# TensorE program of a two-layer recurrent kernel: the second layer's output projection and the end of each batch trip

A Trainium2 kernel in raw Bass, reviewed for correctness before it was run.

## The reference

~~~python
import numpy as np
import jax
import jax.numpy as jnp
def _softmax(x, axis=-1):
    return jax.nn.softmax(x, axis=axis)
def _gelu(x):
    return jax.nn.gelu(x, approximate=True)
def _silu(x):
    return jax.nn.silu(x)
def _sigmoid(x):
    return jax.nn.sigmoid(x)
def _layernorm(x, axis=-1, eps=1e-05):
    m = jnp.mean(x, axis=axis, keepdims=True)
    v = jnp.var(x, axis=axis, keepdims=True)
    return (x - m) / jnp.sqrt(v + eps)
def _scatter_add(tgt, idx, src, axis=0):
    return tgt.at[idx].add(src)
def _segment_sum(src, seg, n):
    return jax.ops.segment_sum(src, seg, n)
kernel_name = 'mk_recurrent_d2_jaxref_r8_b9d7a4'
def setup_inputs(seed: int=0):
    np.random.seed(seed)
    _w = jnp.asarray
    def _L0_attn_setup():
        import jax, jax.numpy as jnp
        import numpy as np
        B, S, DM = (2, 256, 256)
        H, KVH, HD = (16, 4, 128)
        REP = H // KVH
        ROPE_BASE = 10000.0
        EPS = 1e-06
        def _rope_tables(seq_len, dim):
            inv_freq = 1.0 / ROPE_BASE ** (jnp.arange(0, dim, 2, dtype=jnp.float32) / dim)
            t = jnp.arange(seq_len, dtype=jnp.float32)
            freqs = jnp.outer(t, inv_freq)
            emb = jnp.concatenate([freqs, freqs], -1)
            return (jnp.cos(emb), jnp.sin(emb))
        def _rotate_half(x):
            d = x.shape[-1] // 2
            return jnp.concatenate([-x[..., d:], x[..., :d]], axis=-1)
        key = jax.random.key(seed)
        k0, k1, k2, k3, k4 = jax.random.split(key, 5)
        w = lambda k, o, i: jax.random.normal(k, (o, i), jnp.float32) * (1.0 / np.sqrt(i))
        return {'x': jax.random.normal(k0, (B, S, DM), jnp.float32), 'Wq': w(k1, H * HD, DM), 'Wk': w(k2, KVH * HD, DM), 'Wv': w(k3, KVH * HD, DM), 'Wo': w(k4, DM, H * HD)}
    _L0_attn_in = _L0_attn_setup()
    def _L0_ffn_setup():
        import jax, jax.numpy as jnp
        import numpy as np
        TOP_K = 2
        key = jax.random.key(seed)
        ks = jax.random.split(key, 6)
        B, S, H, F, E = (1, 256, 256, 176, 8)
        Fs = 2 * F
        std = jnp.float32(0.02)
        return {'hidden_states': jax.random.normal(ks[0], (B, S, H), jnp.float32), 'gate_weight': jax.random.normal(ks[1], (E, H), jnp.float32) * std, 'gate_up_weights': jax.random.normal(ks[2], (E, 2 * F, H), jnp.float32) * std, 'down_weights': jax.random.normal(ks[3], (E, H, F), jnp.float32) * std, 'shared_gate_up': jax.random.normal(ks[4], (2 * Fs, H), jnp.float32) * std, 'shared_down': jax.random.normal(ks[5], (H, Fs), jnp.float32) * std}
    _L0_ffn_in = _L0_ffn_setup()
    def _L1_attn_setup():
        import jax, jax.numpy as jnp
        import numpy as np
        B, L, DM = (2, 256, 256)
        H, P, N = (32, 64, 64)
        D_INNER = H * P
        PROJ = 2 * D_INNER + 2 * H * N + H
        EPS = 1e-05
        key = jax.random.key(seed)
        k0, k1, k2 = jax.random.split(key, 3)
        return {'x': jax.random.normal(k0, (B, L, DM), jnp.float32), 'W_in': jax.random.normal(k1, (PROJ, DM), jnp.float32) * DM ** (-0.5), 'W_out': jax.random.normal(k2, (DM, D_INNER), jnp.float32) * D_INNER ** (-0.5), 'gamma': jnp.ones((D_INNER,), jnp.float32), 'beta': jnp.zeros((D_INNER,), jnp.float32), 'D': jnp.ones((H, P), jnp.float32)}
    _L1_attn_in = _L1_attn_setup()
    def _L1_ffn_setup():
        import jax, jax.numpy as jnp
        import numpy as np
        DIM = 256
        HID = 704
        ZERO_POINT = 128.0
        def _qlinear(x, wq, scale):
            W = (wq.astype(jnp.float32) - ZERO_POINT) * scale[:, None]
            return jnp.einsum('bsd,hd->bsh', x, W)
        key = jax.random.key(seed)
        ks = jax.random.split(key, 7)
        B, S = (4, 256)
        sg = jax.random.uniform(ks[1], (HID,)) * (0.02 / np.sqrt(DIM)) + 0.0001
        su = jax.random.uniform(ks[3], (HID,)) * (0.02 / np.sqrt(DIM)) + 0.0001
        sd = jax.random.uniform(ks[5], (DIM,)) * (0.02 / np.sqrt(HID)) + 0.0001
        return {'x': jax.random.normal(ks[0], (B, S, DIM), dtype=jnp.float32), 'wq_gate': jax.random.randint(ks[2], (HID, DIM), 0, 32, dtype=jnp.int32), 's_gate': sg, 'wq_up': jax.random.randint(ks[4], (HID, DIM), 0, 32, dtype=jnp.int32), 's_up': su, 'wq_down': jax.random.randint(ks[6], (DIM, HID), 0, 32, dtype=jnp.int32), 's_down': sd}
    _L1_ffn_in = _L1_ffn_setup()
    _d = {'L0_attn_x': _L0_attn_in['x'], 'L0_attn_Wq': _L0_attn_in['Wq'], 'L0_attn_Wk': _L0_attn_in['Wk'], 'L0_attn_Wv': _L0_attn_in['Wv'], 'L0_attn_Wo': _L0_attn_in['Wo'], 'L0_ffn_gate_weight': _L0_ffn_in['gate_weight'], 'L0_ffn_gate_up_weights': _L0_ffn_in['gate_up_weights'], 'L0_ffn_down_weights': _L0_ffn_in['down_weights'], 'L0_ffn_shared_gate_up': _L0_ffn_in['shared_gate_up'], 'L0_ffn_shared_down': _L0_ffn_in['shared_down'], 'L1_attn_W_in': _L1_attn_in['W_in'], 'L1_attn_W_out': _L1_attn_in['W_out'], 'L1_attn_gamma': _L1_attn_in['gamma'], 'L1_attn_beta': _L1_attn_in['beta'], 'L1_attn_D': _L1_attn_in['D'], 'L1_ffn_wq_gate': _L1_ffn_in['wq_gate'], 'L1_ffn_s_gate': _L1_ffn_in['s_gate'], 'L1_ffn_wq_up': _L1_ffn_in['wq_up'], 'L1_ffn_s_up': _L1_ffn_in['s_up'], 'L1_ffn_wq_down': _L1_ffn_in['wq_down'], 'L1_ffn_s_down': _L1_ffn_in['s_down']}
    _x0 = _d['L0_attn_x']
    _d['L0_attn_x'] = jax.random.normal(jax.random.fold_in(jax.random.key(seed), 1), (2, 1024, 256), dtype=_x0.dtype)
    del _x0
    return _d
def reference(L0_attn_x, L0_attn_Wq, L0_attn_Wk, L0_attn_Wv, L0_attn_Wo, L0_ffn_gate_weight, L0_ffn_gate_up_weights, L0_ffn_down_weights, L0_ffn_shared_gate_up, L0_ffn_shared_down, L1_attn_W_in, L1_attn_W_out, L1_attn_gamma, L1_attn_beta, L1_attn_D, L1_ffn_wq_gate, L1_ffn_s_gate, L1_ffn_wq_up, L1_ffn_s_up, L1_ffn_wq_down, L1_ffn_s_down):
    def _L0_attn_ref(x, Wq, Wk, Wv, Wo):
        import jax, jax.numpy as jnp
        import numpy as np
        B, S, DM = (2, 256, 256)
        H, KVH, HD = (16, 4, 128)
        REP = H // KVH
        ROPE_BASE = 10000.0
        EPS = 1e-06
        def _rope_tables(seq_len, dim):
            inv_freq = 1.0 / ROPE_BASE ** (jnp.arange(0, dim, 2, dtype=jnp.float32) / dim)
            t = jnp.arange(seq_len, dtype=jnp.float32)
            freqs = jnp.outer(t, inv_freq)
            emb = jnp.concatenate([freqs, freqs], -1)
            return (jnp.cos(emb), jnp.sin(emb))
        def _rotate_half(x):
            d = x.shape[-1] // 2
            return jnp.concatenate([-x[..., d:], x[..., :d]], axis=-1)
        bsz, seq_len, _ = x.shape
        q = (x @ Wq.T).reshape(bsz, seq_len, H, HD).transpose(0, 2, 1, 3)
        k = (x @ Wk.T).reshape(bsz, seq_len, KVH, HD).transpose(0, 2, 1, 3)
        v = (x @ Wv.T).reshape(bsz, seq_len, KVH, HD).transpose(0, 2, 1, 3)
        cos, sin = _rope_tables(seq_len, HD)
        cos, sin = (cos[None, None], sin[None, None])
        q = q * cos + _rotate_half(q) * sin
        k = k * cos + _rotate_half(k) * sin
        k = jnp.repeat(k, REP, axis=1)
        v = jnp.repeat(v, REP, axis=1)
        qf = jax.nn.elu(q) + 1.0
        kf = jax.nn.elu(k) + 1.0
        qf_t = qf.transpose(2, 0, 1, 3)
        kf_t = kf.transpose(2, 0, 1, 3)
        v_t = v.transpose(2, 0, 1, 3)
        def step(carry, inp):
            state, z = carry
            q_s, k_s, v_s = inp
            state = state + k_s[..., :, None] * v_s[..., None, :]
            z = z + k_s
            num = jnp.einsum('bhe,bhed->bhd', q_s, state)
            den = jnp.einsum('bhe,bhe->bh', q_s, z)[..., None] + EPS
            return ((state, z), num / den)
        init = (jnp.zeros((bsz, H, HD, HD), x.dtype), jnp.zeros((bsz, H, HD), x.dtype))
        _, out = jax.lax.scan(step, init, (qf_t, kf_t, v_t))
        out = out.transpose(1, 0, 2, 3).reshape(bsz, seq_len, H * HD)
        return out @ Wo.T
    def _L0_ffn_ref(hidden_states, gate_weight, gate_up_weights, down_weights, shared_gate_up, shared_down):
        import jax, jax.numpy as jnp
        import numpy as np
        TOP_K = 2
        B, S, H = hidden_states.shape
        E, twoF, _ = gate_up_weights.shape
        F = twoF // 2
        T = B * S
        x = hidden_states.reshape(T, H)
        logits = x @ gate_weight.T
        scores = jax.nn.softmax(logits, axis=-1)
        topk_w, topk_idx = jax.lax.top_k(scores, TOP_K)
        combine = jnp.zeros((T, E), x.dtype).at[jnp.arange(T)[:, None], topk_idx].add(topk_w)
        gu = jnp.einsum('th,efh->tef', x, gate_up_weights)
        act = jax.nn.silu(gu[..., :F]) * gu[..., F:]
        y = jnp.einsum('tef,te,ehf->th', act, combine, down_weights)
        Fs = shared_gate_up.shape[0] // 2
        sgu = x @ shared_gate_up.T
        sact = jax.nn.silu(sgu[:, :Fs]) * sgu[:, Fs:]
        y = y + sact @ shared_down.T
        return y.reshape(B, S, H)
    def _L1_attn_ref(x, W_in, W_out, gamma, beta, D):
        import jax, jax.numpy as jnp
        import numpy as np
        B, L, DM = (2, 256, 256)
        H, P, N = (32, 64, 64)
        D_INNER = H * P
        PROJ = 2 * D_INNER + 2 * H * N + H
        EPS = 1e-05
        Bz, Lz, _ = x.shape
        zxbca = x @ W_in.T
        x_t, z_t, b_t, c_t, a_log = jnp.split(zxbca, [D_INNER, 2 * D_INNER, 2 * D_INNER + H * N, 2 * D_INNER + 2 * H * N], axis=-1)
        x_t = x_t.reshape(Bz, Lz, H, P)
        b_t = b_t.reshape(Bz, Lz, H, N)
        c_t = c_t.reshape(Bz, Lz, H, N)
        decay = jnp.exp(-jnp.exp(a_log))
        def step(states, inp):
            xt, bt, ct, dec = inp
            states = states * dec[:, :, None, None] + xt[..., None] * bt[:, :, None, :]
            yt = jnp.einsum('bhpn,bhn->bhp', states, ct) + xt * D
            return (states, yt)
        init = jnp.zeros((Bz, H, P, N), x.dtype)
        xs = (jnp.moveaxis(x_t, 1, 0), jnp.moveaxis(b_t, 1, 0), jnp.moveaxis(c_t, 1, 0), jnp.moveaxis(decay, 1, 0))
        _, ys = jax.lax.scan(step, init, xs)
        y = jnp.moveaxis(ys, 0, 1).reshape(Bz, Lz, D_INNER)
        y = y * jax.nn.silu(z_t)
        mu = y.mean(-1, keepdims=True)
        var = y.var(-1, keepdims=True)
        y = (y - mu) * jax.lax.rsqrt(var + EPS) * gamma + beta
        return y @ W_out.T
    def _L1_ffn_ref(x, wq_gate, s_gate, wq_up, s_up, wq_down, s_down):
        import jax, jax.numpy as jnp
        import numpy as np
        DIM = 256
        HID = 704
        ZERO_POINT = 128.0
        def _qlinear(x, wq, scale):
            W = (wq.astype(jnp.float32) - ZERO_POINT) * scale[:, None]
            return jnp.einsum('bsd,hd->bsh', x, W)
        gate = _qlinear(x, wq_gate, s_gate)
        gate = jax.nn.silu(gate)
        up = _qlinear(x, wq_up, s_up)
        return _qlinear(gate * up, wq_down, s_down)
    x = L0_attn_x
    xn = _layernorm(x, axis=-1)
    s = _L0_attn_ref(xn, L0_attn_Wq, L0_attn_Wk, L0_attn_Wv, L0_attn_Wo)
    g = _silu(_L0_ffn_ref(xn, L0_ffn_gate_weight, L0_ffn_gate_up_weights, L0_ffn_down_weights, L0_ffn_shared_gate_up, L0_ffn_shared_down))
    x = x + s * g
    xn = _layernorm(x, axis=-1)
    s = _L1_attn_ref(xn, L1_attn_W_in, L1_attn_W_out, L1_attn_gamma, L1_attn_beta, L1_attn_D)
    g = _silu(_L1_ffn_ref(xn, L1_ffn_wq_gate, L1_ffn_s_gate, L1_ffn_wq_up, L1_ffn_s_up, L1_ffn_wq_down, L1_ffn_s_down))
    x = x + s * g
    return x
_drawn_inputs = setup_inputs
def setup_inputs(seed=0):
    import zlib
    import numpy as np
    out = dict(_drawn_inputs(seed))
    spreads = {'L1_attn_gamma': (1.0, 0.6), 'L1_attn_beta': (0.0, 0.8), 'L1_attn_D': (1.0, 0.6)}
    factors = {'L0_attn_Wq': 8.0,
     'L0_attn_Wk': 8.0,
     'L0_attn_Wv': 8.0,
     'L0_attn_Wo': 8.0,
     'L0_ffn_gate_weight': 8.0,
     'L0_ffn_gate_up_weights': 8.0,
     'L0_ffn_down_weights': 8.0,
     'L0_ffn_shared_gate_up': 8.0,
     'L0_ffn_shared_down': 8.0,
     'L1_attn_W_in': 8.0,
     'L1_attn_W_out': 8.0,
     'L1_ffn_s_gate': 8.0,
     'L1_ffn_s_up': 8.0,
     'L1_ffn_s_down': 8.0}
    for name, (base, spread) in spreads.items():
        noise = np.random.default_rng([zlib.crc32(name.encode()), seed]).standard_normal(out[name].shape)
        drawn = base * np.exp(spread * noise) if base else spread * noise
        out[name] = jnp.asarray(drawn.astype(out[name].dtype))
    for name, factor in factors.items():
        out[name] = (out[name] * factor).astype(out[name].dtype)
    return out
~~~

## The kernel before

This version failed with a data race:

~~~text
PsumBankConflict: PSUM bank conflict (core 0): DVE READ(ps) and the earlier PE WRITE(ps) both use PSUM bank 4, partitions 0-31, and nothing orders them: the earlier instruction is PE instruction #4108 and engine DVE is only synchronized with PE instructions through #4106. Two engines may not access one 2048-byte PSUM bank within the same 32-partition quadrant at the same time, reads included and whether or not their bytes overlap (here partitions 0-127 on PE and 0-127 on DVE): the bank is one single-ported RAM per partition and the hardware does not arbitrate. On trn2 the NEFF runs to completion and NRT reports TRAINIUM_NC_ERROR_TYPE_PSUM_COLLISION (NRT_EXEC_COMPLETED_WITH_ERR, code 1004), a colliding read can return corrupted data and a colliding Activation or DVE write is mostly dropped; measured for every pairing of a PE write, an Activation read or write and a DVE read or write in one block, clean across quadrants and across banks. Order the two with a semaphore wait, or put them on different banks. (neuron-cc's scheduler fences such pairs, in a pass concourse does not run; Tile serializes the accesses to each PSUM bank.)
Prior Instruction I-7581 :  PE Matmult out=[dt.float32@ps_set+2304:[[4096, 128], [1, 256]]] in=[dt.float32@affine_set+256:[[512, 128], [1, 256]], dt.float32@ones_set:[[128, 128], [1, 128]]] start_tensor_calc=True stop_tensor_calc=True tile_size=(128, 128) tile_position=(0, 0)  update:S[affine_mm]++1
[cut]
~~~

Parts that the change does not touch are left out, as marked.

~~~python
from contextlib import ExitStack
import numpy as np
import concourse.bass as bass
from concourse import mybir
P = 128
F32 = mybir.dt.float32
F32R = mybir.dt.float32r
I32 = mybir.dt.int32
ALU = mybir.AluOpType
ACT = mybir.ActivationFunctionType
AX = mybir.AxisListType
B = 2
T = 1024
DM = 256
KT = DM // P
NC = T // P
HALF = 512
INNER = 2048
NT = INNER // P
KVH, REP = 4, 4
ROT = REP + 1
QKV = (REP + 2) * P
NE = 8
FE = 176
SHARED = 2 * FE
NF0 = 14
EXPERT_TILES = NE * FE // P
F0 = tuple(range(EXPERT_TILES, NF0)) + tuple(range(EXPERT_TILES))
SHARED_TILES = NF0 - EXPERT_TILES
HID = 704
NF1 = 6
NF = NF0 + NF1
FW = KT * 2 * P + DM
HP = 16
XZBC = 4 * P
YSLOTS = 3
STATES = NC - 1
SUFFIX = 8
SH = 32
LN_EPS = 1e-5
DEN_EPS = 1e-6
ZERO_POINT = 128.0
SPLITS = ((0, 0), (0, 1), (1, 0))
PHASES = 5
CONSTS = 9
RAWS = KVH + HP
PARTS = 3
# ... lines 48 to 58 left out
COMB_LOADS = [sum(len(expert_rows(t)) for t in range(k, EXPERT_TILES, 2)) for k in range(2)]
# ... lines 60 to 66 left out
def build(nc, a):
    with ExitStack() as ctx:
        events = {}
        def event(name, owner, credit=16):
            e = Event(ctx.enter_context(nc.semaphore(name)), credit)
            events.setdefault(owner, []).append(e)
            return e
        def sem(name):
            return ctx.enter_context(nc.semaphore(name))
        def fixed(name, shape, dt=F32):
            return ctx.enter_context(nc.sbuf_tensor(name, shape, dt))
# ... lines 78 to 106 left out
        def group():
            made = ExitStack()
            def shared(name, shape, dt=F32):
                return made.enter_context(nc.sbuf_tensor(name, shape, dt))
# ... lines 111 to 119 left out
        ctx.enter_context(nc.sbuf_tensor("fw_raw_place", [P, 2 * FW], F32))
# ... lines 121 to 144 left out
        ctx.enter_context(nc.sbuf_tensor("y_place", [P, NC * INNER], F32))
# ... lines 146 to 206 left out
        ps = ctx.enter_context(nc.psum_tensor("ps", [P, 8, 512], F32))
        comb_dram = nc.dram_tensor("comb_dram", (NE, T), F32, kind="Internal").ap()
        dec_dram = nc.dram_tensor("dec_dram", (3, SH, T), F32, kind="Internal").ap()
# ... lines 210 to 449 left out
        def _(pe):
# ... lines 451 to 489 left out
            def out_proj0(b):
# ... lines 491 to 512 left out
                ln_transposes((b * 2 + 1) * NC + NC - 1, 1)
            def out_proj1(b):
                last = 2 * HP * (b + 1) - 1
                if b == 0:
# ... lines 517 to 551 left out
            for b in range(0, B):
# ... lines 553 to 594 left out
                    u = 2 * n + hf
                    pe.wait_ge(a_vT.sem, a_vT.done(u))
                    pe.wait_ge(a_kv.sem, a_kv.done(2 * u - 1))
                    for c in range(4):
                        mm = nc.tensor.transpose(ps[:, 7, c * P:(c + 1) * P], vT[:, c * P:(c + 1) * P], ident4[:, 0:P])
                    mm.then_inc(a_trv.sem, 1)
                def k_turn(n, hf):
                    u = 2 * n + hf
                    pe.wait_ge(a_qk.sem, a_qk.done(u * ROT))
                    pe.wait_ge(a_kv.sem, a_kv.done(2 * u))
                    for c in range(4):
                        mm = nc.tensor.transpose(ps[:, 7, c * P:(c + 1) * P], kT[:, (4 * hf + c) * P:(4 * hf + c + 1) * P], ident4[:, 0:P])
                    mm.then_inc(a_trk.sem, 1)
                def att_score(n, c):
                    m = n * NC + c
                    if c % 4 == 0:
                        pe.wait_ge(a_qk.sem, a_qk.done((2 * n + c // 4) * ROT + ROT - 1))
                    pe.wait_ge(a_mt.sem, a_mt.done(m - 2))
                    nc.tensor.matmul(ps[:, 2 + c % 2, :], kT[:, c * P:(c + 1) * P], qT[:, :, c * P:(c + 1) * P],
                                     start=True, stop=True).then_inc(a_sc.sem, 1)
                def att_update(n, c):
                    m = n * NC + c
                    if c % 4 == 0:
                        pe.wait_ge(a_kv.sem, a_kv.done(2 * (2 * n + c // 4) + 1))
                    if c == NC - 1:
                        return
                    pe.wait_ge(a_st.sem, a_st.done(m - 1))
                    nc.tensor.matmul(ps[:, 6, 0:P + 1], k_tok[:, c, :], v_tok[:, c, :], start=True, stop=True).then_inc(a_up.sem, 1)
                def att_numerator(n, c):
                    m = n * NC + c
                    pe.wait_ge(a_mt.sem, a_mt.done(m))
                    pe.wait_ge(a_st.sem, a_st.done(m - 1))
                    pe.wait_ge(a_out.sem, a_out.done(m - 1))
                    for h in range(REP):
                        out = ps[:, 4 + h // 2, (h % 2) * (P + 1):(h % 2 + 1) * (P + 1)]
                        nc.tensor.matmul(out, mt[:, c % 2, h * P:(h + 1) * P], v_tok[:, c, :], start=True, stop=False)
                        mm = nc.tensor.matmul(out, qT[:, h, c * P:(c + 1) * P], att_state[:, c % 2, :], start=False, stop=True)
                    mm.then_inc(a_nd.sem, 1)
                def att_head(i, last):
                    n = b * KVH + i
                    for hf in range(2):
                        q_ahead, kv_ahead = not last or hf == 0, not last
                        nxt = (n + hf, i + hf, 1 - hf)
                        turn = (n + hf, 1 - hf)
                        c = 4 * hf
                        att_score(n, c + 1)
                        if q_ahead:
                            att_project(*nxt, 2)
                        att_update(n, c)
                        att_numerator(n, c)
                        if q_ahead:
                            v_turn(*turn)
                            att_project(*nxt, 3)
                        att_score(n, c + 2)
                        if q_ahead:
                            att_project(*nxt, 4)
                        att_update(n, c + 1)
                        att_numerator(n, c + 1)
                        if q_ahead:
                            k_turn(*turn)
                            att_project(*nxt, 5)
                        att_score(n, c + 3)
                        att_update(n, c + 2)
                        att_numerator(n, c + 2)
                        if kv_ahead:
                            att_project(n + 1, i + 1, hf, 0)
                        att_update(n, c + 3)
                        att_numerator(n, c + 3)
                        if kv_ahead:
                            att_project(n + 1, i + 1, hf, 1)
                        if q_ahead:
                            att_score(n + hf, (c + 4) % NC)
                pe.wait_ge(a_clear, b + 1)
                for t in range(REP + 2):
                    att_project(b * KVH, 0, 0, t)
                v_turn(b * KVH, 0)
                att_project(b * KVH, 0, 1, 0)
                k_turn(b * KVH, 0)
                att_project(b * KVH, 0, 1, 1)
                att_score(b * KVH, 0)
                for i in range(0, KVH - 1):
                    att_head(i, False)
                att_head(KVH - 1, True)
                end_phase(pe, b, 2)
                pe.wait_ge(w_out_in, 16 * (2 * b + 1))
                out_proj0(b)
                end_phase(pe, b, 3)
                for hf in range(2):
                    mm = three_passes(ps[:, 2 + hf, :], lambda l, k: w_dec[l][:, k, :],
                                      lambda r, k: xnT[r][:, k, hf * HALF:(hf + 1) * HALF])
                mm.then_inc(s_loga.sem, 1)
                gate_up(b, NF0, 0)
                pe.wait_ge(s_dec.sem, s_dec.done(b))
                gate_up(b, NF0, 1)
                for u in range(2 * NF1):
                    k = (u + 2) // 2
                    if u + 2 < 2 * NF1:
                        gate_up(b, NF0 + k, u % 2, together=(k == NF1 - 1))
                    down(b, NF0 + u // 2, u % 2, u < 2, u >= 2 * NF1 - 2, rows=(64 if u >= 2 * NF1 - 2 else P))
                def ssm_weights(h):
                    pe.wait_ge(w_hi.sem, w_hi.done(split_ssm(b, h)))
                    pe.wait_ge(w_split.sem, w_split.done(split_ssm(b, h)))
                def project(bank, part, u):
                    hf, w = u % 2, u // 2 % 2
                    return three_passes(ps[:, bank, :], lambda l, k: w_in[w][l][:, k, part * P:(part + 1) * P],
                                        lambda r, k: xnT[r][:, k, hf * HALF:(hf + 1) * HALF])
                def turn(bank, src):
                    for j in range(4):
                        mm = nc.tensor.transpose(ps[:, bank, j * P:(j + 1) * P], src[:, j * P:(j + 1) * P], ident4[:, 0:P])
                    return mm
                def project_x(u):
                    if u % 2 == 0:
                        ssm_weights(u // 2 - b * HP)
                    pe.wait_ge(s_xtok.sem, s_xtok.done(u - 1))
                    project(2, 0, u).then_inc(s_px.sem, 1)
                def project_c(u):
                    pe.wait_ge(s_cp.sem, s_cp.done(u - 1))
                    project(1, 3, u).then_inc(s_pc.sem, 1)
                def project_b(u):
                    pe.wait_ge(s_btok.sem, s_btok.done(u - 1))
                    project(0, 2, u).then_inc(s_pb.sem, 1)
                def project_z(u):
                    pe.wait_ge(s_z.sem, s_z.done(u - 1))
                    project(3, 1, u).then_inc(s_pz.sem, 1)
                def x_turn(u):
                    pe.wait_ge(s_x.sem, s_x.done(u))
                    turn(2, xT[:, u % 2, :]).then_inc(s_trx.sem, 1)
                def b_turn(u):
                    pe.wait_ge(s_bw.sem, s_bw.done(u))
                    turn(0, bTw[:]).then_inc(s_trb.sem, 1)
                def unit_scores(u):
                    pe.wait_ge(s_c.sem, s_c.done(u))
                    pe.wait_ge(s_b.sem, s_b.done(u))
                    pe.wait_ge(s_mt.sem, s_mt.done(2 * u - 1))
                    for j in range(4):
                        toks = slice(j * P, (j + 1) * P)
                        for h in range(2):
                            q = slice(64 * h, 64 * h + 64)
                            mm = nc.tensor.matmul(ps[:, 4 + h, toks], bT[q, toks], cT[q, toks], start=True, stop=True)
                    mm.then_inc(s_sc.sem, 1)
                def unit_updates(u):
                    pe.wait_ge(s_btok.sem, s_btok.done(u))
                    pe.wait_ge(s_xtok.sem, s_xtok.done(u))
                    pe.wait_ge(s_st.sem, s_st.done(state_index(u - 1, 3)))
                    for j in range(4 - u % 2):
                        mm = nc.tensor.matmul(ps[:, 7, j * P:(j + 1) * P], b_tok[:, j, :], x_tok[:, j, :], start=True, stop=True)
                    mm.then_inc(s_up.sem, 1)
                def unit_intra(u):
                    pe.wait_ge(s_xtok.sem, s_xtok.done(u))
                    pe.wait_ge(s_mt.sem, s_mt.done(2 * u + 1))
                    pe.wait_ge(s_yg.sem, s_yg.done(u - 1))
                    for j in range(4):
                        toks = slice(j * P, (j + 1) * P)
                        for h in range(2):
                            q = slice(64 * h, 64 * h + 64)
                            mm = nc.tensor.matmul(ps[q, 6, toks], x_tok[:, j, q], mt1[:, h, toks], start=True, stop=(u % 2 == 0 and j == 0),
                                                  skip_group_check=True)
                    mm.then_inc(s_i.sem, 1)
                def unit_from_states(u):
                    pe.wait_ge(s_cp.sem, s_cp.done(u))
                    for j in range(4):
                        c = 4 * (u % 2) + j
                        if c == 0:
                            continue
                        pe.wait_ge(s_st.sem, s_st.done(state_index(u, j - 1)))
                        mm = nc.tensor.matmul(ps[:, 6, j * P:(j + 1) * P], ssm_state[:, c - 1, :], cTp[:, j * P:(j + 1) * P], start=False, stop=True,
                                              skip_group_check=True)
                    mm.then_inc(s_y.sem, 1)
                def ssm_unit(u):
                    ahead = u < 2 * HP * (b + 1) - 1
                    if ahead:
                        project_x(u + 1)
                        project_b(u + 1)
                        x_turn(u + 1)
                    unit_intra(u)
                    if not ahead:
                        project_z(u)
                        unit_from_states(u)
                        return
                    project_c(u + 1)
                    b_turn(u + 1)
                    unit_from_states(u)
                    project_z(u)
                    unit_scores(u + 1)
                    unit_updates(u + 1)
                u = 2 * b * HP
                for hf in range(2):
                    pe.wait_ge(f_hid.sem, f_hid.done(2 * (b * NF + NF - 1) + hf))
                project_x(u)
                project_b(u)
                project_c(u)
                x_turn(u)
                b_turn(u)
                for hf in range(2):
                    pe.wait_ge(f_sum.sem, f_sum.done(2 * b + hf))
                unit_scores(u)
                unit_updates(u)
                for u in range(2 * b * HP, 2 * (b + 1) * HP):
                    ssm_unit(u)
                out_proj1(b)
                out_proj1(b)
                end_phase(pe, b, 4)
        @block.scalar
        def _(act):
            start(act, "act")
            def split_hi(hi, raw):
                nc.scalar.activation(hi, raw, ACT.Copy).then_inc(w_hi.sem, 1)
            def ln_std_of(n, slot):
                act.wait_ge(ln_var.sem, ln_var.done(n))
                nc.scalar.activation(ln_sd[:, slot, :], ln_mv[:, slot, 1:2], ACT.Sqrt, bias=eps[:, 0:1]).then_inc(ln_std.sem, 1)
            def ln_hi_of(n, c, s):
                act.wait_ge(ln_tr.sem, ln_tr.done(n))
                nc.scalar.activation(xnT[0][:, :, bass.ds(c * P, P)], ps[:, 6 + s, 0:DM].rearrange("p (k c) -> p k c", k=KT),
                                     ACT.Copy).then_inc(ln_hi.sem, 1)
            def silu(b, k, hf, scale=1.0, rows=P):
                u = 2 * (b * NF + k) + hf
                act.wait_ge(f_gu.sem, f_gu.done(u))
                act.wait_ge(f_hid.sem, f_hid.done(u - 2))
                nc.scalar.activation(silu_g[0:rows, hf, :], ps[0:rows, 2 * hf, :], ACT.Silu, scale=scale).then_inc(f_silu.sem, 1)
            def hidden_hi(b, k, hf, scale=1.0, rows=P):
                u = 2 * (b * NF + k) + hf
                act.wait_ge(f_hid.sem, f_hid.done(u))
                act.wait_ge(f_dn.sem, f_dn.done(u - 2))
                nc.scalar.activation(hidT[0][0:rows, hf, :], hid[0:rows, hf, :], ACT.Copy, scale=scale).then_inc(f_hi.sem, 1)
            def weights_hi(b, k, part, raw, bias=0.0):
                n = b * NF + k
                act.wait_ge(fw_in[k % 2], 16 * (n // 2 + 1))
                if part == 0:
                    act.wait_ge(f_gu.sem, f_gu.done(2 * (n - 2) + 1))
                    nc.scalar.activation(fw[k % 2][0][:, 0:KT * 2 * P], raw[:, 0:KT * 2 * P], ACT.Copy, bias=bias).then_inc(f_wgh.sem, 1)
                else:
                    act.wait_ge(f_dn.sem, f_dn.done(2 * (n - 2) + 1))
                    nc.scalar.activation(fw[k % 2][0][:, KT * 2 * P:FW], raw[:, KT * 2 * P:FW], ACT.Copy, bias=bias).then_inc(f_wdh.sem, 1)
            def weights_hi0(b, k, part):
                weights_hi(b, k, part, fw_raw[:, k % 2, :])
            def weights_hi1(b, k, part):
                weights_hi(b, NF0 + k, part, fw_raw[:, k % 2, :].bitcast(I32), -ZERO_POINT)
            def out_proj0(b):
                def turned(c, s, between):
                    n = b * NC + c
                    act.wait_ge(o_mm.sem, o_mm.done(n - 2))
                    for q in range(4):
                        if q == 2:
                            between()
                        act.wait_ge(o_tr.sem, o_tr.done(4 * n + q))
                        nc.scalar.activation(yT[:, s, 4 * q:4 * q + 4, :].rearrange("p t c -> p (t c)"), ps[:, q, :],
                                             ACT.Copy).then_inc(o_yT.sem, 1)
                def step(c, s, last=False):
                    n1 = (b * 2 + 1) * NC + c - 1
                    def root():
                        if c > 0:
                            ln_std_of(n1, 1 - s)
                    if last:
                        root()
                    else:
                        turned(c + 1, 1 - s, root)
                    if c > 0:
                        ln_hi_of(n1, c - 1, 1 - s)
                turned(0, 0, lambda: None)
                for c in range(NC - 1):
                    step(c, c % 2)
                weights_hi1(b, 0, 0)
                weights_hi1(b, 0, 1)
                step(NC - 1, 1, last=True)
                ln_std_of((b * 2 + 1) * NC + NC - 1, 1)
                ln_hi_of((b * 2 + 1) * NC + NC - 1, NC - 1, 1)
            def out_proj1(b, z_silu, y_square):
                def w_hi_of(t):
                    if t == 0:
                        act.wait_ge(s_pz.sem, s_pz.done(2 * HP * (b + 1) - 1))
                    nc.scalar.activation(wo[0][:, t, :], w_out[:, t, :], ACT.Copy).then_inc(p_wh.sem, 1)
                def y_hi(hf, t):
                    n = (2 * b + hf) * NT + t
                    act.wait_ge(p_mm.sem, p_mm.done(n - YSLOTS))
                    act.wait_ge(s_out.sem, s_out.done(2 * (b * HP + t) + hf))
                    nc.scalar.activation(ys[0][:, n % YSLOTS, :], yt[:, t, hf * HALF:(hf + 1) * HALF], ACT.Copy,
                                         scale=gamma_beta[:, t, 0:1]).then_inc(p_yh.sem, 1)
                def inner_std():
                    act.wait_ge(p_var.sem, p_var.done(b))
                    nc.scalar.activation(in_sd[:], in_var[:], ACT.Sqrt, bias=eps[:, 0:1]).then_inc(p_std.sem, 1)
                def mean_shift(c):
                    n = b * NC + c
                    act.wait_ge(p_nm.sem, p_nm.done(b))
                    act.wait_ge(p_base.sem, p_base.done(3 * (n - 2) + 2))
                    nc.scalar.activation(shift[:, c % 2, :], affine[:, 0, :], ACT.Copy, scale=in_nm[:, c:c + 1]).then_inc(p_shift.sem, 1)
                def gate_scaled(c):
                    n = b * NC + c
                    act.wait_ge(p_base.sem, p_base.done(3 * n + 1))
                    nc.scalar.activation(gate[:, c, :], gate[:, c, :], ACT.Copy, scale=in_rs[:, c:c + 1]).then_inc(p_gate.sem, 1)
                last = 2 * HP * (b + 1) - 1
                for t in range(2):
                    y_hi(0, t)
                z_silu(last)
                act.wait_ge(w_out_in, 16 * (2 * b + 2))
                for hf in range(2):
                    for t in range(NT):
                        if hf == 0:
                            w_hi_of(t)
                        if hf == 1 or t >= 2:
                            y_hi(hf, t)
                        if hf == 0 and t == 1:
                            y_square(last)
                            if b == 0:
                                act.wait_ge(affine_mm, 1)
                                nc.scalar.activation(affine[:].rearrange("p x d -> p (x d)"), ps[:, 4, :], ACT.Copy).then_inc(affine_copy, 1)
                        if hf == 0 and t == 8:
                            inner_std()
                        c = (NT * hf + t - 9) // 2
                        if t % 2 == 1 and 0 <= c < NC:
                            mean_shift(c)
                        if t % 2 == 1 and 2 <= c < NC + 2:
                            gate_scaled(c - 2)
            act.wait_ge(consts_in, 16 * CONSTS)
            nc.scalar.activation(router[0][:].rearrange("p k c -> p (k c)"), gate[:, 0, 0:KT * NE], ACT.Copy)
            nc.scalar.activation(w_dec[0][:].rearrange("p k c -> p (k c)"), gate[:, 1, :], ACT.Copy).then_inc(init_step, 1)
            for b in range(0, B):
                for c in range(NC):
                    ln_std_of(b * 2 * NC + c, c)
                for c in range(NC):
                    ln_hi_of(b * 2 * NC + c, c, c % 2)
                    if c == 0:
                        weights_hi0(b, 0, 0)
                        weights_hi0(b, 0, 1)
                end_phase(act, b, 0)
                act.wait_ge(rt_mm.sem, rt_mm.done(b))
                nc.scalar.activation(rt_T[:].rearrange("p (h t) -> p h t", h=2), ps[0:NE, 2:4, :], ACT.Copy).then_inc(rt_copy.sem, 1)
                silu(b, 0, 0)
                act.wait_ge(rt_dve.sem, rt_dve.done(b * 9 + 2))
                nc.scalar.activation(rt_l[:], rt_l[:], ACT.Exp).then_inc(rt_exp.sem, 1)
                def qkv_hi(i, part):
                    if part == 0:
                        act.wait_ge(w_raw_in, 16 * (b * RAWS + i + 1))
                    act.wait_ge(a_proj.sem, a_proj.done((b * KVH + i) * 2 * (REP + 2) - (REP + 1) + 2 * part))
                    cols = slice(part * 2 * P, (part + 1) * 2 * P)
                    split_hi(w_qkv[0][:, :, cols], w_raw[:].rearrange("p (k c) -> p k c", k=KT)[:, :, cols])
                for u in range(2 * NF0):
                    k, hf = u // 2, u % 2
                    if u > 0:
                        silu(b, k, hf)
                    if u == 2:
                        act.wait_ge(rt_combT.sem, rt_combT.done(b))
                        nc.scalar.activation(comb_T[:].rearrange("p (h t) -> p h t", h=2), ps[0:NE, 0:2, :], ACT.Copy).then_inc(rt_combcopy.sem, 1)
                    hidden_hi(b, k, hf)
                    if hf == 0 and k + 1 < NF0:
                        weights_hi0(b, k + 1, 0)
                    if hf == 1 and k + 1 < NF0:
                        weights_hi0(b, k + 1, 1)
                    if k == NF0 - 2 and hf == 1:
                        for part in range(PARTS):
                            qkv_hi(0, part)
                for hf in range(2):
                    act.wait_ge(f_dn.sem, f_dn.done(2 * (b * NF + NF0 - 1) + hf))
                    for x in range(2 * hf, 2 * hf + 2):
                        nc.scalar.activation(gate[:, 2 * x:2 * x + 2, :].rearrange("p c d -> p (c d)"), ps[:, 4 + x, :], ACT.Silu)
                end_phase(act, b, 1)
                def rope_act(n, hf, r):
                    step, k = (2 * n + hf) * ROT + r, (hf * ROT + r) % 2
                    act.wait_ge(a_rot.sem, a_rot.done(step))
                    nc.scalar.activation(ra[:, k], rb[:, k], ACT.Relu, scale=-1.0).then_inc(a_neg.sem, 1)
                    act.wait_ge(a_neg.sem, a_neg.done(step))
                    nc.scalar.activation(ra[:, k], ra[:, k], ACT.Exp, scale=-1.0).then_inc(a_act.sem, 1)
                def v_copy(n, hf):
                    u = 2 * n + hf
                    act.wait_ge(a_proj.sem, a_proj.done(u * (REP + 2) + 1))
                    act.wait_ge(a_trv.sem, a_trv.done(u - 1))
                    nc.scalar.activation(vT[:], ps[:, 1, :], ACT.Copy).then_inc(a_vT.sem, 1)
                def v_tok_copy(n, hf):
                    u = 2 * n + hf
                    act.wait_ge(a_trv.sem, a_trv.done(u))
                    act.wait_ge(a_nd.sem, a_nd.done(4 * u - 5))
                    nc.scalar.activation(v_tok[:, 4 * hf:4 * hf + 4, 0:P], ps[:, 7, :].rearrange("p (c e) -> p c e", e=P), ACT.Copy).then_inc(a_kv.sem, 1)
                def k_tok_copy(n, hf):
                    act.wait_ge(a_trk.sem, a_trk.done(2 * n + hf))
                    nc.scalar.activation(k_tok[:, 4 * hf:4 * hf + 4, :], ps[:, 7, :].rearrange("p (c e) -> p c e", e=P), ACT.Copy).then_inc(a_kv.sem, 1)
                def out_copy(n, i, c):
                    act.wait_ge(a_nd.sem, a_nd.done(n * NC + c))
                    nd = ps[:, 4:6, 0:2 * (P + 1)].rearrange("p b (h e) -> p b h e", e=P + 1)
                    nc.scalar.activation(y[:, c, bass.ds(i * REP * P, REP * P)].rearrange("p (b h e) -> p b h e", b=2, h=2),
                                         nd[:, :, :, 0:P], ACT.Copy)
                    nc.scalar.activation(den[:, c, bass.ds(i * REP, REP)].rearrange("p (b h) -> p b h", b=2),
                                         nd[:, :, :, P], ACT.Copy).then_inc(a_out.sem, 1)
                def att_head(i, last):
                    n = b * KVH + i
                    for hf in range(2):
                        q_ahead, kv_ahead = not last or hf == 0, not last
                        nxt = (n + hf, 1 - hf)
                        c = 4 * hf
                        split = not last and hf == 0
                        if q_ahead:
                            rope_act(*nxt, 1)
                        out_copy(n, i, c)
                        if q_ahead:
                            v_tok_copy(*nxt)
                            rope_act(*nxt, 2)
                        out_copy(n, i, c + 1)
                        if q_ahead:
                            k_tok_copy(*nxt)
                        if split:
                            qkv_hi(i + 1, 0)
                        if q_ahead:
                            rope_act(*nxt, 3)
# ... lines 996 to 1095 left out
                for u in range(u0, u0 + 2 * HP):
                    ssm_unit(u)
                out_proj1(b, z_silu, y_square)
                end_phase(act, b, 4)
        @block.vector
        def _(dve):
# ... lines 1102 to 1155 left out
            def out_proj0(b, divided):
# ... lines 1157 to 1182 left out
                ln_low((b * 2 + 1) * NC + NC - 1, NC - 1, 1)
            def out_proj1(b, add_skip):
                def w_low(t):
                    if t == 0:
# ... lines 1187 to 1240 left out
            for b in range(0, B):
# ... lines 1242 to 1490 left out
                for u in range(u0, u0 + 2 * HP):
                    ssm_unit(u)
                out_proj1(b, add_skip)
                end_phase(dve, b, 4)
def launch_arrays(inputs):
# ... lines 1496 to 1509 left out
    PAD = 0
# ... lines 1511 to 1516 left out
    PAD = int(ZERO_POINT)
# ... lines 1518 to 1524 left out
    W = f["L1_attn_W_in"]
# ... lines 1526 to 1532 left out
    g["ident4"] = np.tile(eye, (1, HALF // P))
    g["causal"] = np.triu(np.ones((P, P), np.float32))
    g["earlier"] = np.tile((np.arange(NE)[None, :] < np.arange(NE)[:, None]).astype(np.float32).reshape(1, -1), (P, 1))
# ... lines 1536 to 1541 left out
def kernel(**inputs):
# ... lines 1543 to 1546 left out
    aps = {k: nc.dram_tensor(f"in_{k}", v.shape, mybir.dt.from_np(v.dtype), kind="ExternalInput").ap() for k, v in arrays.items()}
    aps["out"] = nc.dram_tensor("out_x", (B, T, DM), F32, kind="ExternalOutput").ap()
# ... lines 1549 to 1552 left out
~~~

## The change

The kernel runs linear attention with a gated expert FFN, then a state-space layer with a gated quantised FFN, as hand-scheduled Bass streams joined by semaphores. After the state-space units of a batch, each engine runs its share of `out_proj1`, which normalises and projects the result, and then ends phase 4. The edit makes the TensorE stream call `out_proj1(b)` once per batch, as the scalar and vector streams do. This stops TensorE from rewriting PSUM bank 4 with the affine sums while VectorE is still reading projection results there.

~~~diff
--- before.py
+++ after.py
@@ -791,9 +791,8 @@
                 unit_updates(u)
                 for u in range(2 * b * HP, 2 * (b + 1) * HP):
                     ssm_unit(u)
                 out_proj1(b)
-                out_proj1(b)
                 end_phase(pe, b, 4)
         @block.scalar
         def _(act):
             start(act, "act")
~~~

## The check

The check is the build for the chip, then a run in the instruction-level simulator with its race detector on. The run must end, and the outputs must be finite and agree with the reference within bounds. The ways it can end:

A. it passes
B. a data race: two accesses to the same memory (SBUF, PSUM or DRAM) that nothing orders, a PSUM bank conflict among them
C. a semaphore race: a wait that different increments can meet, or an increment or clear that is not ordered with a wait and can change what the wait sees
D. deadlock or hang: instructions wait on each other for ever, whether the build finds the cycle, the simulator stops, or the run times out
E. NaN or inf turns up in an output or on the way
F. wrong values: finite, but they differ from the reference by more than the check allows
G. a read of memory that was never written or still holds another tile's data, or an access out of bounds
H. the build refuses the kernel: no space, an operand or instruction that the hardware rules do not allow, or a check of the builder such as low-precision accumulation
I. the chip stops the program with an error

## The review, before the run

**The reported race.** The earlier write has offset 2304 = 4·512 + 256, which is bank 4, columns 256 to 511. It carries `affine_mm`, so it is the second affine matmul.

The visible matmul counts for b = 0 help place it. State-space units give 55·32 = 1760 and attention 4·167 = 668. Adding estimates for the FFNs, `out_proj0` and the router gives about 3,700 before `out_proj1`. A three-pass `out_proj1` adds 384.

Instruction #4108 therefore fits the start of the second call. There every wait repeats a value already reached, so PE overwrote bank 4 while DVE read the first call's result. Deleting the repeat removes that cause.

**Counts after the edit.**
- ACT indexes `n = (2 * b + hf) * NT + t`, which is 32 `p_mm` steps per batch. One PE call per batch matches.
- ACT waits for `affine_mm` at 1, only at b == 0, and one call provides it.
- ACT and DVE each call `out_proj1` once, followed by `end_phase(..., b, 4)`.
- `project_z(last)` is in `ssm_unit`, so no projection is lost.

**Deadlock.** In the earlier run DVE was synchronised through #4106, which fits the end of the first call, so batch 0 got almost through. Batch 1 uses the same formulas. `fw_in` uses `n // 2 + 1` with NF = 20 even, so the slot parity holds.

**Attention.** `v_tok_copy` waits for `a_nd.done(4 * u - 5)`, the last numerator of the previous head's same half. Bank 7 alternates through `a_kv.done(2 * u - 1)` and `a_kv.done(2 * u)`. `att_numerator` finishes each start/accumulate pair before the next start in that bank, so its written-bits are sound.

**ACT `out_proj1`.** `mean_shift` runs for c = 0..7 and `gate_scaled` for 0..7. `y_hi` respects YSLOTS = 3.

**Bank 6 in the state-space units (least trusted).** Order is sound: `unit_intra` waits for `s_yg.done(u - 1)`, and `s_y` is raised after `unit_from_states`. The accumulation flags are not.

`unit_intra` issues, for j = 0..3 and both halves h, `matmul(ps[q, 6, toks], ..., start=True, ...)`. All four j share bank 6, and for one h they share the same two quadrants. `unit_from_states` later adds with `start=False` to `ps[:, 6, j * P:(j + 1) * P]`.

The Trainium skill's page "PSUM — Partial Sum Buffer" says a starting matmul clears the written-bits of the whole 2 KiB bank over its quadrants. It adds that a later non-starting matmul overwrites where the bit is clear.

Tracing an odd u:
- The starts at j = 1, 2, 3 each clear the bits of earlier columns. After j = 3 only columns 384 to 511 have bits set.
- `unit_from_states` at j = 0, 1, 2 then finds clear bits and overwrites the intra-chunk term. Only j = 3 adds.

Tracing an even u: j = 0 (c = 0) is skipped, and its data survives because only bits are cleared. j = 1 and 2 are overwritten; j = 3 adds.

Chunks 1, 2, 4, 5 and 6 of 8 therefore lose their intra-chunk part, for every head and both batches. A start only at j == 0 would let the later columns overwrite once and then accumulate. `skip_group_check=True` keeps the group check from objecting.

The simulator follows the written-bits, so the loss should reach y, its layernorm, and the output. It is finite and large. The earlier run stopped on the race before any output comparison, so it says nothing against this.

**Remaining doubt.** The reading fails if the simulator clears bits only over the columns a start writes. Hidden code (`down`, the body of `out_proj1`) could hold other faults. Nothing visible produces NaN: the overwritten values are finite.

Chances: A 0.36, B 0.05, C 0.01, D 0.02, E 0.01, F 0.53, G 0.01, H 0.005, I 0.005.

Forecast: F.

## The result

The version gave wrong values.

~~~text
output 0 (2, 1024, 256): relative error 7.310e-01 (under 2e-2 is asked for); farthest at (1, 532, 210): -816.792236328125 for 533.071533203125
~~~

## The repair

A later version passed the same check. Against the failing version:

~~~diff
--- before.py
+++ after.py
@@ -741,19 +741,19 @@
                     mm.then_inc(s_up.sem, 1)
                 def unit_intra(u):
                     pe.wait_ge(s_xtok.sem, s_xtok.done(u))
                     pe.wait_ge(s_mt.sem, s_mt.done(2 * u + 1))
                     pe.wait_ge(s_yg.sem, s_yg.done(u - 1))
                     for j in range(4):
                         toks = slice(j * P, (j + 1) * P)
                         for h in range(2):
                             q = slice(64 * h, 64 * h + 64)
-                            mm = nc.tensor.matmul(ps[q, 6, toks], x_tok[:, j, q], mt1[:, h, toks], start=True, stop=(u % 2 == 0 and j == 0),
+                            mm = nc.tensor.matmul(ps[q, 6, toks], x_tok[:, j, q], mt1[:, h, toks], start=(j == 0), stop=(u % 2 == 0 and j == 0),
                                                   skip_group_check=True)
                     mm.then_inc(s_i.sem, 1)
                 def unit_from_states(u):
                     pe.wait_ge(s_cp.sem, s_cp.done(u))
                     for j in range(4):
                         c = 4 * (u % 2) + j
                         if c == 0:
                             continue
                         pe.wait_ge(s_st.sem, s_st.done(state_index(u, j - 1)))
~~~

## Why

**The fault.** It lies in `unit_intra`, which the change does not touch. Its text is the same before and after. The earlier run stopped on the bank 4 conflict, so its output was never compared and this fault could not show.

`unit_intra` writes the intra-chunk term with

`matmul(ps[q, 6, toks], x_tok[:, j, q], mt1[:, h, toks], start=True, ...)`

for j = 0..3 and h = 0, 1. All eight writes go to bank 6. The half h selects partitions 0–63 or 64–127, two whole quadrants each, so the halves do not disturb each other. The four values of j share the same quadrants and differ only in columns.

The Trainium skill's page "PSUM — Partial Sum Buffer" states the rule. A starting matmul clears the written-bits, not the data, over the whole 2 KiB bank in the quadrants it writes. A later matmul without start adds where the bit is set and overwrites where it is clear.

**Order of events in one unit.**
- j = 0 starts: bits are set on columns 0–127.
- j = 1 starts: all bits of the bank are cleared, then set on columns 128–255.
- j = 2 and j = 3 do the same. At the end only columns 384–511 have their bits set, though all 512 columns hold data.
- `unit_from_states` then writes `ps[:, 6, j * P:(j + 1) * P]` with `start=False`. At j = 0, 1 and 2 the bits are clear, so it overwrites the intra-chunk term. At j = 3 it adds.

The chunk is `c = 4 * (u % 2) + j`.
- For even u, c = 0 is skipped by `continue` and its data survives. Chunks 1 and 2 lose the term and chunk 3 is right.
- For odd u, chunks 4, 5 and 6 lose it and chunk 7 is right.

So five of eight chunks lose the intra-chunk part, over every pair of units (two chunks in an even unit, three in an odd one). The tool's farthest point is token 532 = 4·128 + 20. That is in chunk 4, one of the five. The relative error of 7.310e-01 fits so large a loss but was not derived.

**The repair.** It changes one expression, `start=True` to `start=(j == 0)`. At j = 0 each half clears its own quadrants, which also removes the bits left by the previous unit. At j = 1, 2 and 3 the bits are clear, so those matmuls overwrite and set them. After j = 3 all 512 columns have their bits set on all 128 partitions, and every matmul of `unit_from_states` adds. The wait on `s_yg.done(u - 1)` is unchanged.

This is a cure: the arithmetic is now the intended sum, and the version passed the same check. Nothing else differs between the failing and the passing version, so this line alone caused the failure. `stop=(u % 2 == 0 and j == 0)` and `skip_group_check=True` stay as they were, and the values came right with them unchanged.

**The change itself.** The repaired version keeps the single `out_proj1(b)` and passes with the race detector on. Removing the second call therefore did end the bank 4 conflict and brought no fault that the check sees.

**Not settled.** No run shows which tokens were right and which wrong beyond the farthest one. The prediction that chunks 0, 3 and 7 were undisturbed is not run. Nor is it shown which DVE read of bank 4 met the earlier PE write.

## On a chip

The fault would do harm on a chip: the skill's PSUM page reports, measured on trn2, that a second starting matmul in a bank and quadrant makes the first group's next accumulation overwrite, with no error raised. The kernel would finish and return wrong numbers for the affected chunks.

## The review in hindsight

The review named both the cause and the letter. The deciding step was to leave the changed line and trace the written-bits of bank 6 over j: "After j = 3 only columns 384 to 511 have bits set." It then carried this through the `continue` at c = 0 and arrived at chunks 1, 2, 4, 5 and 6. The reported token 532 lies in chunk 4. It also proposed a start only at j == 0, which is the repair.

It saw as well that the earlier run "says nothing against this", because that run ended on the race before any comparison.

One step was weaker than it reads. The placing of #4108 rests on "adding estimates" for parts not counted out, and "so batch 0 got almost through" was then used against a deadlock. The conclusion about the repeated call held, but the matching counts of one PE call against one ACT and one DVE call per batch were the firmer ground.

The chance of 0.36 left on a pass came from doubt whether the simulator clears bits over the whole bank. It does follow the written-bits, and the result agrees with clearing over the bank.

## What to carry to other kernels

When several column slices of one PSUM bank and quadrant are written first and accumulated onto later, only the first matmul issued there may start; each later start clears the bits of the slices before it. Trace the bits slice by slice, through every `start=False` matmul onto the bank, and take special care where a group check is switched off. When a change removes a race, read also the code that the stopped run never had compared, since that run gave no evidence about the values.
